# Layer 0 attention lookup: node table split into three bf16 parts, bf16 one-hot, a join step on the Vector engine, and a new stage order

A Trainium2 kernel in raw Bass, reviewed for correctness before it was run.

## The reference

~~~python
import numpy as np
import jax
import jax.numpy as jnp
def _softmax(x, axis=-1):
    return jax.nn.softmax(x, axis=axis)
def _gelu(x):
    return jax.nn.gelu(x, approximate=True)
def _silu(x):
    return jax.nn.silu(x)
def _sigmoid(x):
    return jax.nn.sigmoid(x)
def _layernorm(x, axis=-1, eps=1e-05):
    m = jnp.mean(x, axis=axis, keepdims=True)
    v = jnp.var(x, axis=axis, keepdims=True)
    return (x - m) / jnp.sqrt(v + eps)
def _scatter_add(tgt, idx, src, axis=0):
    return tgt.at[idx].add(src)
def _segment_sum(src, seg, n):
    return jax.ops.segment_sum(src, seg, n)
kernel_name = 'mk_gnn_resnorm_d4_gnn_r8_aa5807'
def setup_inputs(seed: int=0):
    np.random.seed(seed)
    _w = jnp.asarray
    def _rec_inputs():
        import jax
        import jax.numpy as jnp
        _gk = jax.random.key(seed)
        x = -0.0005121 + 1.001 * jax.random.normal(jax.random.fold_in(_gk, 1), (12500, 32), jnp.float32)
        src = jax.random.randint(jax.random.fold_in(_gk, 2), (400000,), 0, 12500, jnp.int32)
        dst = jnp.minimum((12500 * jax.random.uniform(jax.random.fold_in(_gk, 3), (400000,)) ** 2.0).astype(jnp.int32), 99999)
        _o = jnp.argsort(dst, stable=True)
        src = src[_o]
        dst = dst[_o]
        edge_attr_16 = 0.000254156 + 0.999948 * jax.random.normal(jax.random.fold_in(_gk, 12), (400000, 16), jnp.float32)
        edge_attr_2 = jax.random.uniform(jax.random.fold_in(_gk, 13), (400000, 2), jnp.float32, 0.0, 1)
        return (x, src, dst, edge_attr_16, edge_attr_2)
    x, src, dst, edge_attr_16, edge_attr_2 = _rec_inputs()
    def _L0_gnn_setup():
        import jax, jax.numpy as jnp
        import numpy as np
        N_NODES = 12500
        N_EDGES = 200000
        DIM1 = 32
        LEAKY_SLOPE = 0.01
        key = jax.random.key(seed)
        k1, k2, k3, k4 = jax.random.split(key, 4)
        h = jax.random.normal(k1, (N_NODES, DIM1), dtype=jnp.float32)
        attn_w = jax.random.normal(k2, (2 * DIM1,), dtype=jnp.float32) * (1.0 / np.sqrt(2 * DIM1))
        src = jax.random.randint(k3, (N_EDGES,), 0, N_NODES, dtype=jnp.int32)
        dst = jax.random.randint(k4, (N_EDGES,), 0, N_NODES, dtype=jnp.int32)
        return {'h': h, 'attn_w': attn_w, 'src': src, 'dst': dst}
    _L0_gnn_all = _L0_gnn_setup()
    _L0_gnn_in = {k: v for k, v in _L0_gnn_all.items() if k in ('attn_w',)}
    del _L0_gnn_all
    def _L1_gnn_setup():
        import jax, jax.numpy as jnp
        import numpy as np
        N_NODES = 6250
        N_EDGES = 100000
        NODE_D, EDGE_D = (32, 16)
        FLOW_IN, FLOW_H, FLOW_OUT = (2 * NODE_D + EDGE_D, 64, 64)
        NODE_H, NODE_OUT = (64, 32)
        def _mlp(h, W1, b1, W2, b2):
            h = jax.nn.relu(h @ W1 + b1)
            return h @ W2 + b2
        key = jax.random.key(seed)
        ks = jax.random.split(key, 8)
        return {'x': jax.random.normal(ks[0], (N_NODES, NODE_D), dtype=jnp.float32), 'edge_index': jax.random.randint(ks[1], (2, N_EDGES), 0, N_NODES, dtype=jnp.int64), 'edge_attr': jax.random.normal(ks[2], (N_EDGES, EDGE_D), dtype=jnp.float32), 'Wf1': jax.random.normal(ks[3], (FLOW_IN, FLOW_H), dtype=jnp.float32) * (1.0 / np.sqrt(FLOW_IN)), 'bf1': jnp.zeros((FLOW_H,), dtype=jnp.float32), 'Wf2': jax.random.normal(ks[4], (FLOW_H, FLOW_OUT), dtype=jnp.float32) * (1.0 / np.sqrt(FLOW_H)), 'bf2': jnp.zeros((FLOW_OUT,), dtype=jnp.float32), 'Wn1': jax.random.normal(ks[5], (FLOW_OUT, NODE_H), dtype=jnp.float32) * (1.0 / np.sqrt(FLOW_OUT)), 'bn1': jnp.zeros((NODE_H,), dtype=jnp.float32), 'Wn2': jax.random.normal(ks[6], (NODE_H, NODE_OUT), dtype=jnp.float32) * (1.0 / np.sqrt(NODE_H)), 'bn2': jnp.zeros((NODE_OUT,), dtype=jnp.float32)}
    _L1_gnn_all = _L1_gnn_setup()
    _L1_gnn_in = {k: v for k, v in _L1_gnn_all.items() if k in ('Wf1', 'bf1', 'Wf2', 'bf2', 'Wn1', 'bn1', 'Wn2', 'bn2')}
    del _L1_gnn_all
    def _L2_gnn_setup():
        import jax, jax.numpy as jnp
        import numpy as np
        import itertools
        N = 12500
        E = 200000
        DIM = 2
        K = 5
        K_TOT = K ** DIM
        IS_OPEN = True
        M_IN = 32
        M_OUT = 32
        S = 2 ** DIM
        def spline_basis_deg1(pseudo):
            scale = K - 1 if IS_OPEN else K
            p = pseudo * scale
            lo_f = jnp.floor(p)
            frac = p - lo_f
            lo = lo_f.astype(jnp.int32)
            strides = [K ** d for d in range(DIM)]
            bases, idxs = ([], [])
            for s in itertools.product((0, 1), repeat=DIM):
                b = jnp.ones(p.shape[0], p.dtype)
                flat = jnp.zeros(p.shape[0], jnp.int32)
                for d, sd in enumerate(s):
                    b = b * (frac[:, d] if sd else 1.0 - frac[:, d])
                    i = lo[:, d] + sd
                    i = jnp.clip(i, 0, K - 1) if IS_OPEN else jnp.mod(i, K)
                    flat = flat + i * strides[d]
                bases.append(b)
                idxs.append(flat)
            return (jnp.stack(bases, axis=1), jnp.stack(idxs, axis=1))
        key = jax.random.key(seed)
        k1, k2, k3, k4, k5, k6 = jax.random.split(key, 6)
        x = jax.random.normal(k1, (N, M_IN), dtype=jnp.float32)
        edge_index = jax.random.randint(k2, (2, E), 0, N, dtype=jnp.int64)
        pseudo = jax.random.uniform(k3, (E, DIM), dtype=jnp.float32)
        bound = 1.0 / np.sqrt(M_IN * K_TOT)
        weight = jax.random.uniform(k4, (K_TOT, M_IN, M_OUT), jnp.float32, -bound, bound)
        root_weight = jax.random.uniform(k5, (M_IN, M_OUT), jnp.float32, -bound, bound)
        bias = jax.random.uniform(k6, (M_OUT,), jnp.float32, -bound, bound)
        return {'x': x, 'edge_index': edge_index, 'pseudo': pseudo, 'weight': weight, 'root_weight': root_weight, 'bias': bias}
    _L2_gnn_all = _L2_gnn_setup()
    _L2_gnn_in = {k: v for k, v in _L2_gnn_all.items() if k in ('weight', 'root_weight', 'bias')}
    del _L2_gnn_all
    def _L3_gnn_setup():
        import jax, jax.numpy as jnp
        import numpy as np
        N = 12500
        E = 200000
        F_IN = 32
        F_OUT = 32
        key = jax.random.key(seed)
        k1, k2, k3, k4, k5 = jax.random.split(key, 5)
        x = jax.random.normal(k1, (N, F_IN), dtype=jnp.float32)
        edge_src = jax.random.randint(k2, (E,), 0, N, dtype=jnp.int32)
        edge_dst = jax.random.randint(k3, (E,), 0, N, dtype=jnp.int32)
        bound = 1.0 / np.sqrt(2 * F_IN)
        W = jax.random.uniform(k4, (2 * F_IN, F_OUT), minval=-bound, maxval=bound, dtype=jnp.float32)
        b = jax.random.uniform(k5, (F_OUT,), minval=-bound, maxval=bound, dtype=jnp.float32)
        return {'x': x, 'W': W, 'b': b, 'edge_src': edge_src, 'edge_dst': edge_dst}
    _L3_gnn_all = _L3_gnn_setup()
    _L3_gnn_in = {k: v for k, v in _L3_gnn_all.items() if k in ('W', 'b')}
    del _L3_gnn_all
    return {'x': x, 'src': src, 'dst': dst, 'edge_attr_16': edge_attr_16, 'edge_attr_2': edge_attr_2, 'L0_gnn_attn_w': _L0_gnn_in['attn_w'], 'L1_gnn_Wf1': _L1_gnn_in['Wf1'], 'L1_gnn_bf1': _L1_gnn_in['bf1'], 'L1_gnn_Wf2': _L1_gnn_in['Wf2'], 'L1_gnn_bf2': _L1_gnn_in['bf2'], 'L1_gnn_Wn1': _L1_gnn_in['Wn1'], 'L1_gnn_bn1': _L1_gnn_in['bn1'], 'L1_gnn_Wn2': _L1_gnn_in['Wn2'], 'L1_gnn_bn2': _L1_gnn_in['bn2'], 'L2_gnn_weight': _L2_gnn_in['weight'], 'L2_gnn_root_weight': _L2_gnn_in['root_weight'], 'L2_gnn_bias': _L2_gnn_in['bias'], 'L3_gnn_W': _L3_gnn_in['W'], 'L3_gnn_b': _L3_gnn_in['b']}
def reference(x, src, dst, edge_attr_16, edge_attr_2, L0_gnn_attn_w, L1_gnn_Wf1, L1_gnn_bf1, L1_gnn_Wf2, L1_gnn_bf2, L1_gnn_Wn1, L1_gnn_bn1, L1_gnn_Wn2, L1_gnn_bn2, L2_gnn_weight, L2_gnn_root_weight, L2_gnn_bias, L3_gnn_W, L3_gnn_b):
    import jax
    import jax.numpy as jnp
    def _L0_gnn_ref(h, attn_w, src, dst):
        import jax, jax.numpy as jnp
        import numpy as np
        N_NODES = 12500
        N_EDGES = 200000
        DIM1 = 32
        LEAKY_SLOPE = 0.01
        N, d = h.shape
        s_src = h @ attn_w[:d]
        s_dst = h @ attn_w[d:]
        e = s_src[src] + s_dst[dst]
        e = jnp.where(e >= 0, e, LEAKY_SLOPE * e)
        m = jax.ops.segment_max(e, dst, num_segments=N)
        ex = jnp.exp(e - m[dst])
        denom = jax.ops.segment_sum(ex, dst, num_segments=N)
        alpha = ex / denom[dst]
        out = jax.ops.segment_sum(h[src] * alpha[:, None], dst, num_segments=N)
        return out
    def _L1_gnn_ref(x, edge_index, edge_attr, Wf1, bf1, Wf2, bf2, Wn1, bn1, Wn2, bn2):
        import jax, jax.numpy as jnp
        import numpy as np
        N_NODES = 6250
        N_EDGES = 100000
        NODE_D, EDGE_D = (32, 16)
        FLOW_IN, FLOW_H, FLOW_OUT = (2 * NODE_D + EDGE_D, 64, 64)
        NODE_H, NODE_OUT = (64, 32)
        def _mlp(h, W1, b1, W2, b2):
            h = jax.nn.relu(h @ W1 + b1)
            return h @ W2 + b2
        past, future = (edge_index[0], edge_index[1])
        x_p = x[past]
        x_f = x[future]
        flow_fwd = jnp.concatenate([x_f, x_p, edge_attr], axis=1)
        flow_bwd = jnp.concatenate([x_p, x_f, edge_attr], axis=1)
        flow_total_in = jnp.concatenate([flow_fwd, flow_bwd], axis=0)
        flow_processed = _mlp(flow_total_in, Wf1, bf1, Wf2, bf2)
        dest = jnp.concatenate([future, past], axis=0)
        flow_total = jax.ops.segment_sum(flow_processed, dest, num_segments=x.shape[0])
        return _mlp(flow_total, Wn1, bn1, Wn2, bn2)
    def _L2_gnn_ref(x, edge_index, pseudo, weight, root_weight, bias):
        import jax, jax.numpy as jnp
        import numpy as np
        import itertools
        N = 12500
        E = 200000
        DIM = 2
        K = 5
        K_TOT = K ** DIM
        IS_OPEN = True
        M_IN = 32
        M_OUT = 32
        S = 2 ** DIM
        def spline_basis_deg1(pseudo):
            scale = K - 1 if IS_OPEN else K
            p = pseudo * scale
            lo_f = jnp.floor(p)
            frac = p - lo_f
            lo = lo_f.astype(jnp.int32)
            strides = [K ** d for d in range(DIM)]
            bases, idxs = ([], [])
            for s in itertools.product((0, 1), repeat=DIM):
                b = jnp.ones(p.shape[0], p.dtype)
                flat = jnp.zeros(p.shape[0], jnp.int32)
                for d, sd in enumerate(s):
                    b = b * (frac[:, d] if sd else 1.0 - frac[:, d])
                    i = lo[:, d] + sd
                    i = jnp.clip(i, 0, K - 1) if IS_OPEN else jnp.mod(i, K)
                    flat = flat + i * strides[d]
                bases.append(b)
                idxs.append(flat)
            return (jnp.stack(bases, axis=1), jnp.stack(idxs, axis=1))
        n = x.shape[0]
        row, col = (edge_index[0], edge_index[1])
        basis, idx = spline_basis_deg1(pseudo)
        x_j = x[col]
        h = jnp.zeros((n * K_TOT, x.shape[1]), dtype=x.dtype)
        for s in range(S):
            keys = row * K_TOT + idx[:, s]
            h = h + jax.ops.segment_sum(basis[:, s, None] * x_j, keys, num_segments=n * K_TOT)
        h = h.reshape(n, K_TOT, x.shape[1])
        out = jnp.einsum('nki,kio->no', h, weight)
        deg = jax.ops.segment_sum(jnp.ones(row.shape[0], x.dtype), row, num_segments=n)
        out = out / jnp.clip(deg, 1.0)[:, None]
        out = out + x @ root_weight + bias
        return out
    def _L3_gnn_ref(x, W, b, edge_src, edge_dst):
        import jax, jax.numpy as jnp
        import numpy as np
        N = 12500
        E = 200000
        F_IN = 32
        F_OUT = 32
        n = x.shape[0]
        msgs = x[edge_src]
        summed = jax.ops.segment_sum(msgs, edge_dst, num_segments=n)
        cnt = jax.ops.segment_sum(jnp.ones_like(edge_dst, dtype=x.dtype), edge_dst, num_segments=n)
        neigh_mean = summed / jnp.maximum(cnt, 1.0)[:, None]
        h = jnp.concatenate([x, neigh_mean], axis=1)
        return jax.nn.relu(h @ W + b)
    edge_index = jnp.stack([src, dst])
    x = _layernorm(x + _L0_gnn_ref(x, L0_gnn_attn_w, src, dst), axis=-1)
    x = _layernorm(x + _L1_gnn_ref(x, edge_index, edge_attr_16, L1_gnn_Wf1, L1_gnn_bf1, L1_gnn_Wf2, L1_gnn_bf2, L1_gnn_Wn1, L1_gnn_bn1, L1_gnn_Wn2, L1_gnn_bn2), axis=-1)
    x = _layernorm(x + _L2_gnn_ref(x, edge_index, edge_attr_2, L2_gnn_weight, L2_gnn_root_weight, L2_gnn_bias), axis=-1)
    x = _layernorm(x + _L3_gnn_ref(x, L3_gnn_W, L3_gnn_b, src, dst), axis=-1)
    return x
_drawn_inputs = setup_inputs
def setup_inputs(seed=0):
    import zlib
    import numpy as np
    out = dict(_drawn_inputs(seed))
    spreads = {'L1_gnn_bf1': (0.0, 0.1),
     'L1_gnn_bf2': (0.0, 0.1),
     'L1_gnn_bn1': (0.0, 2.0),
     'L1_gnn_bn2': (0.0, 0.8)}
    factors = {'edge_attr_2': 5.095, 'L2_gnn_weight': 2.685, 'L2_gnn_bias': 2.895}
    for name, (base, spread) in spreads.items():
        noise = np.random.default_rng([zlib.crc32(name.encode()), seed]).standard_normal(out[name].shape)
        drawn = base * np.exp(spread * noise) if base else spread * noise
        out[name] = jnp.asarray(drawn.astype(out[name].dtype))
    for name, factor in factors.items():
        out[name] = (out[name] * factor).astype(out[name].dtype)
    return out
~~~

## The kernel before

This version passed the check below.

Parts that the change does not touch are left out, as marked.

~~~python
from contextlib import ExitStack
import numpy as np
import concourse.bass as bass
from concourse import mybir
F32 = mybir.dt.float32
I32 = mybir.dt.int32
I16 = mybir.dt.int16
ALU = mybir.AluOpType
ACT = mybir.ActivationFunctionType
AX = mybir.AxisListType.X
P = 128
N = 12500
E = 400000
D = 32
NB = -(-N // P)
NP = NB * P
TPC = 4
CE = P * TPC
RING = 4
PAIR = 2
CH = -(-E // (CE * RING * PAIR)) * RING * PAIR
TB = PAIR * TPC
CB = CH // PAIR
EP = CH * CE
IT = CH // RING
EA = 16
FH = 64
HW = FH + 1
KS = 5
DUMP = NP
TR = NP + P
BIG = 1.0e30
SLOPE = 0.01
EPS = 1e-5
LAG = 2
GB = 7
NS = NB // GB
RG = 112
NG = CH // RG
VW = 256
def build(nc, t):
    with ExitStack() as top:
        of_layer = []
        def sbuf(ctx, name, shape, dt=F32):
            return ctx.enter_context(nc.sbuf_tensor(name, shape, dt))
        def psum(ctx, name, cols):
            return ctx.enter_context(nc.psum_tensor(name, [P, cols], F32))
        def sem(ctx, name):
            handle = nc.alloc_semaphore(name=name)
# ... lines 50 to 61 left out
        ranges_dram = nc.dram_tensor("ranges_dram", (CH, 4), I32, kind="Internal").ap()
        x_gathered = nc.dram_tensor("x_gathered", (CH, P, TPC * D), F32, kind="Internal").ap()
        flow_rows = nc.dram_tensor("flow_rows", (NP, 2 * FH), F32, kind="Internal").ap()
        flow_sums = [nc.dram_tensor(f"flow_sums{j}", (TR, HW), F32, kind="Internal").ap() for j in range(TPC)]
        spline_sums = [nc.dram_tensor(f"spline_sums{j}", (TR, D), F32, kind="Internal").ap() for j in range(TPC)]
        x3_rows = nc.dram_tensor("x3_rows", (NP, D), F32, kind="Internal").ap()
# ... lines 68 to 73 left out
        X = sbuf(top, "X", [P, NB, D])
# ... lines 75 to 93 left out
        def further_blocks(eng, r, visit, signal=None, value=None):
            first, last = visit_regs[eng.engine][r]
            with eng.If_lt(first, last):
# ... lines 97 to 101 left out
                with eng.Fori(begin + 1, end + 1) as b:
                    eng.reg_add(visits_seen[eng.engine], visits_seen[eng.engine], 1)
                    visit(b, eng.snap(visits_seen[eng.engine]))
        def cols(tensor, c, n):
            return tensor[:, bass.ds(c * n, n)]
        def one_hot_T(out, dst_row, b):
# ... lines 108 to 119 left out
        def add_to_block(b, width, sums):
            a = acc[:, bass.ds(b, 1), 0:width].rearrange("p o f -> p (o f)")
            return nc.vector.tensor_tensor(a, a, sums, ALU.add)
        def add_further(r, c, width, on, ps_x, x_ready, x_done, x_added, added):
            def visit(b, k):
                one_hot(on[:, r, :, :], c, b).then_inc(x_ready, 1)
                nc.vector.wait_ge(x_done, k)
                nc.vector.reg_add(visits_added, visits_added, 1)
                add_to_block(b, width, ps_x[:, 0:width]).then_inc(x_added, 1)
                nc.vector.wait_ge(x_added, nc.vector.snap(visits_added))
            further_blocks(nc.vector, r, visit, added, c + 3)
        def read_further(r, onT, dst_row, x_ready, x_done, got, value):
            def visit(b, k):
                one_hot_T(onT[:, r % 2, :], dst_row[:, r, :], b).then_inc(x_ready, 1)
                nc.vector.wait_ge(x_done, k)
            further_blocks(nc.vector, r, visit, got, value)
        def same_src(out, src_row, src_col):
            return nc.vector.tensor_tensor(out, src_row.rearrange("q (p j) -> q j p", j=TPC),
                                           src_col.unsqueeze(2).to_broadcast([P, TPC, P]), ALU.is_equal)
        with ExitStack() as ctx:
# ... lines 140 to 149 left out
            with nc.Block() as block:
# ... lines 151 to 180 left out
                def _(dve):
                    dve.memset(lh[:], 0.0)
                    dve.wait_ge(loaded, 16 * NG)
                    dve.tensor_copy(dst_col[:], dst_int[:].rearrange("p c j -> p (c j)"))
                    dve.tensor_reduce(low[:], dst_int[:], AX, ALU.min).then_inc(minmax, 1)
                    dve.tensor_reduce(high[:], dst_int[:], AX, ALU.max).then_inc(minmax, 1)
                    for g in range(NG):
                        for k, op in enumerate((ALU.min, ALU.max)):
                            dve.wait_ge(turned, 2 * g + k + 1)
                            dve.tensor_reduce(lh[0:RG, g, k:k + 1], ps[k][0:RG, 0:P], AX,
                                              op).then_inc(reduced, 1)
                    dve.wait_ge(reduced, 2 * NG)
                    dve.tensor_copy(lh_int[:], lh[:]).then_inc(as_int, 1)
                    dve.wait_ge(as_int, 1)
                    dve.tensor_single_scalar(lh_int[:], lh_int[:], P.bit_length() - 1,
                                             ALU.arith_shift_right).then_inc(as_int, 1)
                @block.tensor
                def _(pe):
                    pe.wait_ge(consts, 5)
                    pe.wait_ge(minmax, 2)
                    for g in range(NG):
                        for k, v in enumerate((low, high)):
                            if g:
                                pe.wait_ge(reduced, 2 * (g - 1) + k + 1)
                            pe.transpose(ps[k][0:RG, 0:P], v[:, g * RG:(g + 1) * RG],
                                         ident[:]).then_inc(turned, 1)
        with ExitStack() as layer0:
            s_src = sbuf(layer0, "s_src", [P, CH * TPC])
            s_max = sbuf(layer0, "s_max", [P, NB])
            att = sbuf(layer0, "att", [P, NB, 2])
            w_att = sbuf(layer0, "w_att", [P, 2 * D])
            with ExitStack() as ctx:
                idx = sbuf(ctx, "idx_a", [P, RING, TPC], I32)
                rows = sbuf(ctx, "rows_a", [P, RING, TPC, D])
                dst_row = sbuf(ctx, "dst_row_a", [P, RING, CE], I32)
                xw = sbuf(ctx, "xw", [P, 2, TPC, D])
                s_col = sbuf(ctx, "s_col", [P, RING, TPC])
                mask = sbuf(ctx, "mask", [P, 2, CE])
                masked = sbuf(ctx, "masked", [P, CE])
                top_s = sbuf(ctx, "top_s", [P, 2])
                ps = [psum(ctx, f"ps_s{k}", CE) for k in range(2)]
                w_loaded = sem(ctx, "w_loaded")
                idx_in, rows_in, src_in, kept = (sems(ctx, n) for n in ("a_idx_in", "a_rows_in", "a_src_in", "a_kept"))
                ready, used, weighed, logit = (sem(ctx, n) for n in ("a_ready", "a_used", "a_weighed", "a_logit"))
                spread, masked_ok, max_ok, folded = (sem(ctx, n) for n in ("a_spread", "a_masked", "a_max", "a_folded"))
                extra, tick = sem(ctx, "a_extra"), sem(ctx, "a_tick")
                with nc.Block() as block:
                    @block.sync
                    def _(sp):
                        sp.dma_start(w_att[:], t["L0_gnn_attn_w"].partition_broadcast(P)).then_inc(w_loaded, 16)
                        def load(c, u, r):
# ... lines 232 to 236 left out
                            sp.dma_start(idx[:, r, :], src_chunks[c]).then_inc(idx_in[r], 16)
                            sp.dma_start(dst_row[:, r, :], dst_rows[c].to_broadcast([P, CE])).then_inc(src_in[r], 16)
                        staggered(sp, (0, load))
                        for r in range(RING):
# ... lines 241 to 265 left out
                    def _(dve):
                        dve.reg_mov(visits_seen[dve.engine], 0)
                        dve.sem_inc(folded, 2)
                        dve.memset(s_max[:], -BIG).then_inc(ready, 1)
                        dve.wait_ge(ready, 1)
                        dve.wait_ge(w_loaded, 16)
# ... lines 272 to 279 left out
                        def fold(b):
                            m = s_max[:, bass.ds(b, 1)]
                            return dve.tensor_tensor(m, m, top_s[:, 0:1], ALU.max)
                        def weigh(c, u, r):
                            dve.wait_ge(rows_in[r], came(u, TPC))
                            dve.tensor_tensor(xw[:, r % 2, :, :], rows[:, r, :, :],
                                              w_att[:, 0:D].unsqueeze(1).to_broadcast([P, TPC, D]),
                                              ALU.mult).then_inc(weighed, 1)
                            load_range(dve, c, r)
                            dve.wait_ge(src_in[r], came(u, 1))
                            mask_out(r, first_block(dve, r)).then_inc(masked_ok, 1)
                            dve.wait_ge(weighed, c + 1)
                            dve.tensor_reduce(s_col[:, r, :], xw[:, r % 2, :, :], AX, ALU.add).then_inc(logit, 1)
                        def maxima(c, u, r):
                            dve.wait_ge(logit, c + 1)
# ... lines 295 to 301 left out
                            def visit(b, k):
                                dve.wait_ge(ready, c + 2)
                                mask_out(r, b).then_inc(extra, 1)
                                dve.reg_add(visits_added, visits_added, 1)
                                dve.wait_ge(extra, dve.snap(visits_added))
                                went_on(dve, dve_went_on)
                                take_max(r).then_inc(extra, 1)
                                dve.reg_add(visits_added, visits_added, 1)
                                dve.wait_ge(extra, dve.snap(visits_added))
                                fold(b).then_inc(extra, 1)
                                dve.reg_add(visits_added, visits_added, 1)
                                dve.wait_ge(extra, dve.snap(visits_added))
                            further_blocks(dve, r, visit)
                            dve.wait_ge(ready, c + 2)
                            dve.sem_inc(folded, 1)
                            dve.sem_inc(used, 1)
                        dve.reg_mov(visits_added, 0)
                        staggered(dve, (0, weigh), (1, maxima))
            with ExitStack() as ctx:
                xw = sbuf(ctx, "xw_n", [P, NB, D])
                lin = sbuf(ctx, "lin", [P, NB])
                step = sem(ctx, "att_step")
                with nc.Block() as block:
                    @block.vector
                    def _(dve):
                        dve.tensor_tensor(xw[:], X[:], w_att[:, D:2 * D].unsqueeze(1).to_broadcast([P, NB, D]),
                                          ALU.mult).then_inc(step, 1)
                        dve.memset(acc[:], 0.0)
                        dve.wait_ge(step, 1)
                        dve.tensor_reduce(att[:, :, 0], xw[:], AX, ALU.add).then_inc(step, 1)
                        dve.wait_ge(step, 2)
                        dve.tensor_tensor(lin[:], s_max[:], att[:, :, 0], ALU.add).then_inc(step, 1)
                        dve.wait_ge(step, 3)
                        dve.scalar_tensor_tensor(out=att[:, :, 1], in0=lin[:], scalar=SLOPE, in1=lin[:],
                                                 op0=ALU.mult, op1=ALU.max)
            with ExitStack() as ctx:
                rows = sbuf(ctx, "rows_b", [P, RING, TB, D])
                dst_row = sbuf(ctx, "dst_row_b", [P, RING, PAIR * CE], I32)
                pair_ranges = sbuf(ctx, "pair_ranges", [1, CB * 4], I32)
                onT = sbuf(ctx, "onT_b", [P, 2, PAIR * CE])
                on = sbuf(ctx, "on_b", [P, RING, TB, P])
                lin = sbuf(ctx, "lin_b", [P, 2, TB])
                logits = sbuf(ctx, "logits", [P, 2, TB])
                shifted = sbuf(ctx, "shifted", [P, 2, TB])
                H = sbuf(ctx, "H_b", [P, RING, TB, D + 1])
                ps_g = [psum(ctx, f"ps_gb{k}", 512) for k in range(2)]
                ps_s = [psum(ctx, f"ps_sb{k}", 512) for k in range(2)]
                ps_x = psum(ctx, "ps_xb", 512)
                rows_in, dst_in = sems(ctx, "b_rows_in"), sems(ctx, "b_dst_in")
                dst_used, pair_ok = sem(ctx, "b_dst_used"), sem(ctx, "b_pair")
                names = ("b_onT", "b_on", "b_got", "b_lin", "b_logit", "b_shift", "b_exp", "b_H",
                         "b_sum", "b_added", "b_xr", "b_xd", "b_xa")
                onT_ok, on_ok, got, lin_ok, logit_ok, shift_ok, exp_ok, H_ok, summed, added, x_ready, x_done, \
                    x_added = (sem(ctx, n) for n in names)
                with nc.Block() as block:
                    @block.sync
                    def _(sp):
                        def load_dst(c, u, r):
                            sp.wait_ge(dst_used, c + 1)
                            went_on(sp, sp_went_on)
                            sp.dma_start(dst_row[:, r, :],
                                         dst_pairs[c].to_broadcast([P, PAIR * CE])).then_inc(dst_in[r], 16)
                        def load_rows(c, u, r):
                            if reused(c):
                                sp.wait_ge(H_ok, c - RING + 1)
                                went_on(sp, sp_went_on)
                            sp.dma_start(rows[:, r, :, :].rearrange("p (g j) f -> p g (j f)", g=PAIR),
                                         x_gathered[bass.ds(c * PAIR, PAIR)].rearrange("g p f -> p g f")
                                         ).then_inc(rows_in[r], 16)
                        staggered(sp, (0, load_dst), (0, load_rows), chunks=CB)
                    @block.scalar
                    def _(act):
                        def exponentials(c, u, r):
                            act.wait_ge(shift_ok, c + 1)
                            act.activation(H[:, r, :, D], shifted[:, r % 2, :], ACT.Exp).then_inc(exp_ok, 1)
                        staggered(act, (0, exponentials), chunks=CB)
                    @block.tensor
                    def _(pe):
                        pe.reg_mov(visits_seen[pe.engine], 0)
                        pe.wait_ge(pair_ok, 2)
                        def read(r, b, start):
                            for j in range(TB):
                                last = pe.matmul(ps_g[r % 2][:, 2 * j:2 * j + 2], onT[:, r % 2, j * P:(j + 1) * P],
                                                 att[:, bass.ds(b, 1), :].rearrange("p o f -> p (o f)"),
                                                 start=start and j == 0, stop=True, skip_group_check=True)
                            return last
                        def add_up(out, r):
                            for j in range(TB):
                                last = pe.matmul(out[:, 0:D + 1], on[:, r, j, :], H[:, r, j, :],
                                                 start=j == 0, stop=j == TB - 1)
                            return last
                        def read_nodes(c, u, r):
                            load_range(pe, c, r, pair_ranges)
                            pe.wait_ge(onT_ok, c + 1)
                            read(r, first_block(pe, r), True).then_inc(got, 1)
                            def visit(b, k):
                                pe.wait_ge(x_ready, k)
                                read(r, b, False).then_inc(x_done, 1)
                            further_blocks(pe, r, visit)
                        def sum_first(c, u, r):
                            pe.wait_ge(added, c + 1)
                            pe.wait_ge(on_ok, c + 1)
                            pe.wait_ge(H_ok, c + 1)
                            add_up(ps_s[r % 2], r).then_inc(summed, 1)
                        def sum_further(c, u, r):
                            def visit(b, k):
                                pe.wait_ge(x_ready, k)
                                add_up(ps_x, r).then_inc(x_done, 1)
                            further_blocks(pe, r, visit)
                        staggered(pe, (0, read_nodes), (2, sum_first), (3, sum_further), chunks=CB)
                    @block.vector
                    def _(dve):
                        dve.reg_mov(visits_seen[dve.engine], 0)
                        dve.reg_mov(visits_added, 0)
                        span = ranges[:].rearrange("o (c g k) -> o c g k", g=PAIR, k=4)
                        joint = pair_ranges[:].rearrange("o (c k) -> o c k", k=4)
                        for k, op in enumerate((ALU.min, ALU.max)):
                            dve.tensor_tensor(joint[:, :, k], span[:, :, 0, k], span[:, :, 1, k],
                                              op).then_inc(pair_ok, 1)
                        dve.wait_ge(pair_ok, 2)
                        dve.sem_inc(dst_used, RING)
                        dve.sem_inc(added, 2)
                        def pair(r):
                            return ps_g[r % 2][:, 0:2 * TB].rearrange("p (j k) -> p j k", k=2)
                        def linear(c, u, r):
                            dve.wait_ge(got, c + 1)
                            dve.tensor_tensor(lin[:, r % 2, :], pair(r)[:, :, 0], cols(s_src, c, TB),
                                              ALU.add).then_inc(lin_ok, 1)
                        def by_node(c, u, r):
                            load_range(dve, c, r, pair_ranges)
                            dve.wait_ge(dst_in[r], came(u, 1))
                            one_hot_T(onT[:, r % 2, :], dst_row[:, r, :], first_block(dve, r)).then_inc(onT_ok, 1)
                        def leaky(c, u, r):
                            dve.wait_ge(lin_ok, c + 1)
                            dve.scalar_tensor_tensor(out=logits[:, r % 2, :], in0=lin[:, r % 2, :], scalar=SLOPE,
                                                     in1=lin[:, r % 2, :], op0=ALU.mult,
                                                     op1=ALU.max).then_inc(logit_ok, 1)
                        def by_edge(c, u, r):
                            one_hot(on[:, r, :, :], c, first_block(dve, r)).then_inc(on_ok, 1)
                        def shift(c, u, r):
                            dve.wait_ge(logit_ok, c + 1)
                            dve.tensor_tensor(shifted[:, r % 2, :], logits[:, r % 2, :], pair(r)[:, :, 1],
                                              ALU.subtract).then_inc(shift_ok, 1)
                        def weigh(c, u, r):
                            dve.wait_ge(exp_ok, c + 1)
                            dve.wait_ge(rows_in[r], came(u, 1))
                            dve.tensor_tensor(H[:, r, :, 0:D], rows[:, r, :, :],
                                              H[:, r, :, D:D + 1].to_broadcast([P, TB, D]),
                                              ALU.mult).then_inc(H_ok, 1)
                        def further_nodes(c, u, r):
                            read_further(r, onT, dst_row, x_ready, x_done, got, c + 1)
                            dve.wait_ge(onT_ok, c + 1)
                            dve.sem_inc(dst_used, 1)
                        def add(c, u, r):
                            dve.wait_ge(added, c + 2)
                            dve.wait_ge(summed, c + 1)
                            add_to_block(first_block(dve, r), D + 1, ps_s[r % 2][:, 0:D + 1]).then_inc(added, 1)
                            add_further(r, c, D + 1, on, ps_x, x_ready, x_done, x_added, added)
                        staggered(dve, (1, linear), (0, by_node), (1, leaky), (0, by_edge), (1, shift), (2, weigh),
                                  (0, further_nodes), (3, add), chunks=CB)
        def layernorm_dve(dve, tmp, small, step, v, root_ok, root_from):
            mean, var = small[:, 0, :], small[:, 1, :]
            dve.tensor_reduce(mean, X[:], AX, ALU.add).then_inc(step, 1)
            dve.wait_ge(step, v + 1)
            dve.tensor_scalar(mean, mean, 1.0 / D, None, ALU.mult).then_inc(step, 1)
            dve.wait_ge(step, v + 2)
            dve.tensor_tensor(X[:], X[:], mean.unsqueeze(2).to_broadcast([P, NB, D]), ALU.subtract).then_inc(step, 1)
            dve.wait_ge(step, v + 3)
            dve.tensor_tensor(tmp, X[:], X[:], ALU.mult).then_inc(step, 1)
            dve.wait_ge(step, v + 4)
            dve.tensor_reduce(var, tmp, AX, ALU.add).then_inc(step, 1)
            dve.wait_ge(step, v + 5)
            dve.tensor_scalar(var, var, 1.0 / D, EPS, ALU.mult, ALU.add).then_inc(root_from, 1)
            dve.wait_ge(root_ok, 1)
            dve.reciprocal(var, var).then_inc(step, 1)
            dve.wait_ge(step, v + 6)
            dve.tensor_tensor(X[:], X[:], var.unsqueeze(2).to_broadcast([P, NB, D]), ALU.mult).then_inc(step, 1)
            dve.wait_ge(step, v + 7)
        def layernorm_act(act, small, root_ok, root_from):
            act.wait_ge(root_from, 1)
            act.activation(small[:, 1, :], small[:, 1, :], ACT.Sqrt).then_inc(root_ok, 1)
# ... lines 483 to 488 left out
        with ExitStack() as ctx:
# ... lines 490 to 502 left out
            with nc.Block() as block:
# ... lines 504 to 545 left out
                def _(dve):
                    dve.memset(zero[:], 0.0).then_inc(zero_ok, 1)
                    dve.tensor_scalar(small[:, 0, :], acc[:, :, D], 1e-30, None, ALU.max).then_inc(step, 1)
                    dve.wait_ge(step, 1)
                    dve.reciprocal(small[:, 1, :], small[:, 0, :]).then_inc(step, 1)
                    dve.wait_ge(step, 2)
                    dve.tensor_tensor(tmp[:], acc[:, :, 0:D], small[:, 1, :].unsqueeze(2).to_broadcast([P, NB, D]),
                                      ALU.mult).then_inc(step, 1)
                    dve.wait_ge(step, 3)
                    dve.tensor_tensor(X[:], X[:], tmp[:], ALU.add).then_inc(step, 1)
                    dve.wait_ge(step, 4)
                    layernorm_dve(dve, tmp[:], small, step, 4, root_ok, root_from)
                    dve.memset(acc[:], 0.0)
                    with dve.Fori(0, NS) as k:
                        dve.tensor_copy(xs[:], X[:, bass.ds(k * GB, GB), :]).then_inc(xs_ok, 1)
                        dve.wait_ge(t_ok, k + 1)
                        dve.tensor_copy(xT[:], ps_t[0:D, 0:GB * P]).then_inc(xT_ok, 1)
# ... lines 563 to 566 left out
        with ExitStack() as ctx:
# ... lines 568 to 581 left out
            H = sbuf(ctx, "H_1", [P, RING, TPC, 2, HW])
# ... lines 583 to 596 left out
            with nc.Block() as block:
                @block.sync
                def _(sp):
# ... lines 600 to 607 left out
                    def load(c, u, r):
# ... lines 609 to 613 left out
                        sp.dma_start(idx[:, r, :], src_chunks[c]).then_inc(idx_in[r], 16)
                        sp.dma_start(dst_row[:, r, :], dst_rows[c].to_broadcast([P, CE])).then_inc(edges_in[r], 16)
                        sp.dma_start(attr[:, r, 0:TPC * EA], attr_chunks[c]).then_inc(edges_in[r], 16)
                        sp.dma_start(src_row[:, r, :], src_rows[c].to_broadcast([P, CE])).then_inc(edges_in[r], 16)
                    staggered(sp, (0, load))
                    for j in range(TPC):
# ... lines 620 to 633 left out
                def _(act):
# ... lines 635 to 642 left out
                    def hidden(c, u, r):
                        act.wait_ge(pre_ok, c + 1)
                        act.activation(H[:, r, :, :, 0:FH],
                                       ps_h[r % 2][:].rearrange("p (j h f) -> p j h f", j=TPC, h=2),
                                       ACT.Relu).then_inc(H_ok, 1)
                    act.wait_ge(ones_ok, 2)
                    staggered(act, (0, keep_attrT), (1, give_back), (0, hidden))
                @block.tensor
                def _(pe):
# ... lines 652 to 669 left out
                    def sum_first(c, u, r):
                        pe.wait_ge(added, c + 1)
                        pe.wait_ge(on_ok, c + 1)
                        pe.wait_ge(same_ok, c + 1)
                        pe.wait_ge(H_ok, c + 1)
                        add_up(ps_s[r % 2], r).then_inc(summed, 1)
                        for j in range(TPC):
                            last = pe.matmul(ps_d[r % 2][:, j * HW:(j + 1) * HW], same[:, r, j, :],
                                             H[:, r, j, 1, :], start=True, stop=True)
                        last.then_inc(dsummed, 1)
                    def before_relu(c, u, r):
                        pe.wait_ge(attrT_ok, c + 1)
                        pe.matmul(ps_h[r % 2][:], attrT[:, r % 2, :], w_c[:].rearrange("k j h f -> k (j h f)"),
                                  start=True, stop=True, skip_group_check=True)
                        pe.wait_ge(onT_ok, c + 1)
                        read(r, first_block(pe, r)).then_inc(got, 1)
                        def visit(b, k):
                            pe.wait_ge(x_ready, k)
                            read(r, b).then_inc(x_done, 1)
                        further_blocks(pe, r, visit)
                        pe.wait_ge(rows_in[r], came(u, TPC))
                        pe.matmul(ps_h[r % 2][:], ident[:], rows[:, r, :],
                                  start=False, stop=True, skip_group_check=True).then_inc(pre_ok, 1)
                    def sum_further(c, u, r):
                        def visit(b, k):
                            pe.wait_ge(x_ready, k)
                            add_up(ps_x, r).then_inc(x_done, 1)
                        further_blocks(pe, r, visit)
                    staggered(pe, (0, turn_attr), (1, sum_first), (0, before_relu), (2, sum_further))
                @block.vector
                def _(dve):
# ... lines 701 to 706 left out
                    def one_hots(c, u, r):
                        load_range(dve, c, r)
                        dve.wait_ge(edges_in[r], came(u, 3))
                        dve.wait_ge(got, c + 1)
                        one_hot_T(onT[:, r % 2, :], dst_row[:, r, :], first_block(dve, r)).then_inc(onT_ok, 1)
                        one_hot(on[:, r, :, :], c, first_block(dve, r)).then_inc(on_ok, 1)
                        dve.wait_ge(idx_in[r], came(u, 1))
                        same_src(same[:, r, :, :], src_row[:, r, :], idx[:, r, :]).then_inc(same_ok, 1)
                        dve.tensor_tensor(away[:, r, :], dump_id[:].to_broadcast([P, TPC]), idx[:, r, :],
                                          ALU.subtract).then_inc(away_ok, 1)
                        dve.wait_ge(same_ok, c + 1)
                        dve.tensor_tensor(earlier[:], same[:, r, :, :],
                                          below[:].unsqueeze(1).to_broadcast([P, TPC, P]),
                                          ALU.mult).then_inc(before, 1)
                        dve.wait_ge(before, c + 1)
                        dve.tensor_reduce(repeats[:, r, :], earlier[:], AX, ALU.add).then_inc(counted, 1)
                    def further_nodes(c, u, r):
                        read_further(r, onT, dst_row, x_ready, x_done, got, c + 3)
                    def unique(c, u, r):
                        dve.wait_ge(away_ok, c + 1)
                        dve.wait_ge(counted, c + 1)
                        dve.scalar_tensor_tensor(out=away[:, r, :], in0=repeats[:, r, :], scalar=1.0, in1=away[:, r, :], op0=ALU.min,
                                                 op1=ALU.mult).then_inc(moved, 1)
                        dve.wait_ge(moved, c + 1)
                        dve.wait_ge(drained, c + 1)
                        dve.tensor_tensor(uniq_idx[:, r, :], away[:, r, :], idx[:, r, :], ALU.add).then_inc(uniq_ok, 1)
                        dve.tensor_tensor(cols(uniq, c, TPC), away[:, r, :], idx[:, r, :], ALU.add).then_inc(done, 1)
                    def add(c, u, r):
                        dve.wait_ge(added, c + 2)
                        dve.wait_ge(summed, c + 1)
                        dve.wait_ge(dsummed, c + 1)
                        add_to_block(first_block(dve, r), HW, ps_s[r % 2][:, 0:HW]).then_inc(added, 1)
                        add_further(r, c, HW, on, ps_x, x_ready, x_done, x_added, added)
                    staggered(dve, (0, one_hots), (0, further_nodes), (0, unique), (2, add))
        layer1.close()
        with ExitStack() as ctx:
# ... lines 743 to 763 left out
            with nc.Block() as block:
# ... lines 765 to 806 left out
                def _(dve):
# ... lines 808 to 810 left out
                    for j in range(TPC):
                        dve.wait_ge(part_in[j % 2], 16 * (j // 2 + 1))
                        if j:
                            dve.wait_ge(part_sum, 2 * j)
                            dve.tensor_tensor(deg_src[:], deg_src[:], part[:, j % 2, :, FH], ALU.add).then_inc(part_sum, 1)
                        else:
                            dve.tensor_copy(deg_src[:], part[:, 0, :, FH]).then_inc(part_sum, 1)
                        dve.tensor_tensor(acc[:], acc[:], part[:, j % 2, :, :], ALU.add).then_inc(part_sum, 1)
                    dve.wait_ge(part_sum, 2 * TPC)
                    with dve.Fori(0, NS) as k:
                        dve.tensor_copy(hs[:], acc[:, bass.ds(k * GB, GB), :]).then_inc(hs_ok, 1)
                        dve.wait_ge(t_ok, k + 1)
                        dve.tensor_copy(hT[:], ps_t[0:HW, 0:GB * P]).then_inc(hT_ok, 1)
                        dve.wait_ge(m_ok, k + 1)
                        xb = X[:, bass.ds(k * GB, GB), :]
                        dve.tensor_tensor(xb, xb, ps_m[:, 0:GB * D].rearrange("p (q f) -> p q f", f=D),
                                          ALU.add).then_inc(x_ok, 1)
                    dve.wait_ge(x_ok, NS)
                    layernorm_dve(dve, tmp[:], small, step, 0, root_ok, root_from)
                    dve.memset(acc[:], 0.0)
        clear_semaphores()
        with ExitStack() as ctx:
# ... lines 833 to 846 left out
            U = sbuf(ctx, "U", [P, 2, TPC, KS - 1, D])
# ... lines 848 to 850 left out
            V = sbuf(ctx, "V", [P, TPC, KS, D])
# ... lines 852 to 867 left out
            with nc.Block() as block:
                @block.sync
                def _(sp):
# ... lines 871 to 875 left out
                    def load(c, u, r):
# ... lines 877 to 880 left out
                        sp.dma_start(pseudo[:, r, :], pseudo_chunks[c]).then_inc(edges_in[r], 16)
                        sp.dma_start(dst_row[:, r, :], dst_rows[c].to_broadcast([P, CE])).then_inc(edges_in[r], 16)
                        sp.dma_start(src_row[:, r, :], src_rows[c].to_broadcast([P, CE])).then_inc(edges_in[r], 16)
                    staggered(sp, (0, load))
                    for j in range(TPC):
# ... lines 886 to 920 left out
                def _(pe):
# ... lines 922 to 948 left out
                    def read_nodes(c, u, r):
                        load_range(pe, c, r)
                        pe.wait_ge(onT_ok, c + 1)
                        read(r, first_block(pe, r), True).then_inc(got, 1)
                        def visit(b, k):
                            pe.wait_ge(x_ready, k)
                            read(r, b, False).then_inc(x_done, 1)
                        further_blocks(pe, r, visit)
                    def sum_same(c, u, r):
# ... lines 958 to 966 left out
                def _(dve):
# ... lines 968 to 972 left out
                    def prepare(c, u, r):
                        load_range(dve, c, r)
                        dve.wait_ge(edges_in[r], came(u, 3))
                        dve.tensor_scalar(place[:, r], pseudo[:, r], float(KS - 1), 0.0, ALU.mult,
                                          ALU.max).then_inc(place_ok, 1)
                        one_hot_T(onT[:, r % 2, :], dst_row[:, r, :], first_block(dve, r)).then_inc(onT_ok, 1)
                        dve.wait_ge(place_ok, c * 2 + 1)
                        dve.tensor_scalar(place[:, r], place[:, r], float(KS - 1), None, ALU.min).then_inc(place_ok, 1)
# ... lines 981 to 984 left out
                        dve.tensor_tensor(apart[:, r], place[:, r].unsqueeze(2).to_broadcast([P, TPC * 2, KS]),
                                          knots[:].unsqueeze(1).to_broadcast([P, TPC * 2, KS]),
                                          ALU.subtract).then_inc(apart_ok, 1)
                    def spread(c, u, r):
                        dve.wait_ge(hat_ok, c + 1)
                        dve.wait_ge(got, c + 1)
                        x = ps_g[:, 0:TPC * D].rearrange("p (j f) -> p j f", j=TPC)
                        dve.tensor_tensor(U[:, r % 2], hat[:, r, :, 0, 0:KS - 1].unsqueeze(3)
                                          .to_broadcast([P, TPC, KS - 1, D]),
                                          x.unsqueeze(2).to_broadcast([P, TPC, KS - 1, D]), ALU.mult).then_inc(U_ok, 1)
                        dve.tensor_tensor(U_last[:, r % 2], hat[:, r, :, 0, KS - 1:].to_broadcast([P, TPC, D]), x,
                                          ALU.mult).then_inc(U_ok, 1)
# ... lines 997 to 1240 left out
WEIGHTS = ["L0_gnn_attn_w", "L1_gnn_Wf1", "L1_gnn_bf1", "L1_gnn_Wf2", "L1_gnn_bf2", "L1_gnn_Wn1", "L1_gnn_bn1",
           "L1_gnn_Wn2", "L1_gnn_bn2", "L2_gnn_weight", "L2_gnn_root_weight", "L2_gnn_bias", "L3_gnn_W", "L3_gnn_b"]
def kernel(**inputs):
# ... lines 1244 to 1255 left out
    t = {n: nc.dram_tensor(f"in_{n}", a.shape, mybir.dt.from_np(a.dtype), kind="ExternalInput").ap()
         for n, a in arrays.items()}
    t["out"] = nc.dram_tensor("out_x", (NP, D), F32, kind="ExternalOutput").ap()
# ... lines 1259 to 1262 left out
~~~

## The change

The per-node attention table is read through one-hot matmuls, which ran in fp32. The change stores each fp32 value as three bf16 parts and builds the transposed one-hot in bf16, so the lookup matmuls run on bf16 operands without losing precision. A new stage, `join_parts`, sums the three parts out of PSUM into an fp32 SBUF buffer, and `linear` and `shift` read that buffer. The Vector stages are reordered so that independent work sits between dependent steps.

~~~diff
--- before.py
+++ after.py
@@ -4,8 +4,9 @@
 from concourse import mybir
 F32 = mybir.dt.float32
 I32 = mybir.dt.int32
 I16 = mybir.dt.int16
+BF16 = mybir.dt.bfloat16
 ALU = mybir.AluOpType
 ACT = mybir.ActivationFunctionType
 AX = mybir.AxisListType.X
 P = 128
@@ -206,9 +207,9 @@
                                          ident[:]).then_inc(turned, 1)
         with ExitStack() as layer0:
             s_src = sbuf(layer0, "s_src", [P, CH * TPC])
             s_max = sbuf(layer0, "s_max", [P, NB])
-            att = sbuf(layer0, "att", [P, NB, 2])
+            att = sbuf(layer0, "att", [P, NB, 2, 3], BF16)
             w_att = sbuf(layer0, "w_att", [P, 2 * D])
             with ExitStack() as ctx:
                 idx = sbuf(ctx, "idx_a", [P, RING, TPC], I32)
                 rows = sbuf(ctx, "rows_a", [P, RING, TPC, D])
@@ -319,27 +320,36 @@
                         staggered(dve, (0, weigh), (1, maxima))
             with ExitStack() as ctx:
                 xw = sbuf(ctx, "xw_n", [P, NB, D])
                 lin = sbuf(ctx, "lin", [P, NB])
+                full = sbuf(ctx, "att_full", [P, NB, 2])
                 step = sem(ctx, "att_step")
                 with nc.Block() as block:
                     @block.vector
                     def _(dve):
                         dve.tensor_tensor(xw[:], X[:], w_att[:, D:2 * D].unsqueeze(1).to_broadcast([P, NB, D]),
                                           ALU.mult).then_inc(step, 1)
                         dve.memset(acc[:], 0.0)
                         dve.wait_ge(step, 1)
-                        dve.tensor_reduce(att[:, :, 0], xw[:], AX, ALU.add).then_inc(step, 1)
+                        dve.tensor_reduce(full[:, :, 0], xw[:], AX, ALU.add).then_inc(step, 1)
                         dve.wait_ge(step, 2)
-                        dve.tensor_tensor(lin[:], s_max[:], att[:, :, 0], ALU.add).then_inc(step, 1)
+                        dve.tensor_tensor(lin[:], s_max[:], full[:, :, 0], ALU.add).then_inc(step, 1)
                         dve.wait_ge(step, 3)
-                        dve.scalar_tensor_tensor(out=att[:, :, 1], in0=lin[:], scalar=SLOPE, in1=lin[:],
-                                                 op0=ALU.mult, op1=ALU.max)
+                        dve.scalar_tensor_tensor(out=full[:, :, 1], in0=lin[:], scalar=SLOPE, in1=lin[:],
+                                                 op0=ALU.mult, op1=ALU.max).then_inc(step, 1)
+                        for part in range(3):
+                            dve.wait_ge(step, 4 + 2 * part)
+                            dve.tensor_copy(att[:, :, :, part], full[:]).then_inc(step, 1)
+                            if part < 2:
+                                dve.wait_ge(step, 5 + 2 * part)
+                                dve.tensor_tensor(full[:], full[:], att[:, :, :, part],
+                                                  ALU.subtract).then_inc(step, 1)
             with ExitStack() as ctx:
                 rows = sbuf(ctx, "rows_b", [P, RING, TB, D])
                 dst_row = sbuf(ctx, "dst_row_b", [P, RING, PAIR * CE], I32)
                 pair_ranges = sbuf(ctx, "pair_ranges", [1, CB * 4], I32)
-                onT = sbuf(ctx, "onT_b", [P, 2, PAIR * CE])
+                onT = sbuf(ctx, "onT_b", [P, 2, PAIR * CE], BF16)
+                node_att = sbuf(ctx, "node_att", [P, 2, TB, 2])
                 on = sbuf(ctx, "on_b", [P, RING, TB, P])
                 lin = sbuf(ctx, "lin_b", [P, 2, TB])
                 logits = sbuf(ctx, "logits", [P, 2, TB])
                 shifted = sbuf(ctx, "shifted", [P, 2, TB])
@@ -348,11 +358,11 @@
                 ps_s = [psum(ctx, f"ps_sb{k}", 512) for k in range(2)]
                 ps_x = psum(ctx, "ps_xb", 512)
                 rows_in, dst_in = sems(ctx, "b_rows_in"), sems(ctx, "b_dst_in")
                 dst_used, pair_ok = sem(ctx, "b_dst_used"), sem(ctx, "b_pair")
-                names = ("b_onT", "b_on", "b_got", "b_lin", "b_logit", "b_shift", "b_exp", "b_H",
+                names = ("b_onT", "b_on", "b_got", "b_natt", "b_lin", "b_logit", "b_shift", "b_exp", "b_H",
                          "b_sum", "b_added", "b_xr", "b_xd", "b_xa")
-                onT_ok, on_ok, got, lin_ok, logit_ok, shift_ok, exp_ok, H_ok, summed, added, x_ready, x_done, \
+                onT_ok, on_ok, got, node_att_ok, lin_ok, logit_ok, shift_ok, exp_ok, H_ok, summed, added, x_ready, x_done, \
                     x_added = (sem(ctx, n) for n in names)
                 with nc.Block() as block:
                     @block.sync
                     def _(sp):
@@ -380,10 +390,10 @@
                         pe.reg_mov(visits_seen[pe.engine], 0)
                         pe.wait_ge(pair_ok, 2)
                         def read(r, b, start):
                             for j in range(TB):
-                                last = pe.matmul(ps_g[r % 2][:, 2 * j:2 * j + 2], onT[:, r % 2, j * P:(j + 1) * P],
-                                                 att[:, bass.ds(b, 1), :].rearrange("p o f -> p (o f)"),
+                                last = pe.matmul(ps_g[r % 2][:, 6 * j:6 * j + 6], onT[:, r % 2, j * P:(j + 1) * P],
+                                                 att[:, bass.ds(b, 1), :, :].rearrange("p o k a -> p (o k a)"),
                                                  start=start and j == 0, stop=True, skip_group_check=True)
                             return last
                         def add_up(out, r):
                             for j in range(TB):
@@ -420,13 +430,15 @@
                                               op).then_inc(pair_ok, 1)
                         dve.wait_ge(pair_ok, 2)
                         dve.sem_inc(dst_used, RING)
                         dve.sem_inc(added, 2)
-                        def pair(r):
-                            return ps_g[r % 2][:, 0:2 * TB].rearrange("p (j k) -> p j k", k=2)
+                        def join_parts(c, u, r):
+                            dve.wait_ge(got, c + 1)
+                            dve.tensor_reduce(node_att[:, r % 2], ps_g[r % 2][:, 0:6 * TB].rearrange(
+                                "p (j k a) -> p j k a", k=2, a=3), AX, ALU.add).then_inc(node_att_ok, 1)
                         def linear(c, u, r):
-                            dve.wait_ge(got, c + 1)
-                            dve.tensor_tensor(lin[:, r % 2, :], pair(r)[:, :, 0], cols(s_src, c, TB),
+                            dve.wait_ge(node_att_ok, c + 1)
+                            dve.tensor_tensor(lin[:, r % 2, :], node_att[:, r % 2, :, 0], cols(s_src, c, TB),
                                               ALU.add).then_inc(lin_ok, 1)
                         def by_node(c, u, r):
                             load_range(dve, c, r, pair_ranges)
                             dve.wait_ge(dst_in[r], came(u, 1))
@@ -439,9 +451,9 @@
                         def by_edge(c, u, r):
                             one_hot(on[:, r, :, :], c, first_block(dve, r)).then_inc(on_ok, 1)
                         def shift(c, u, r):
                             dve.wait_ge(logit_ok, c + 1)
-                            dve.tensor_tensor(shifted[:, r % 2, :], logits[:, r % 2, :], pair(r)[:, :, 1],
+                            dve.tensor_tensor(shifted[:, r % 2, :], logits[:, r % 2, :], node_att[:, r % 2, :, 1],
                                               ALU.subtract).then_inc(shift_ok, 1)
                         def weigh(c, u, r):
                             dve.wait_ge(exp_ok, c + 1)
                             dve.wait_ge(rows_in[r], came(u, 1))
@@ -456,10 +468,10 @@
                             dve.wait_ge(added, c + 2)
                             dve.wait_ge(summed, c + 1)
                             add_to_block(first_block(dve, r), D + 1, ps_s[r % 2][:, 0:D + 1]).then_inc(added, 1)
                             add_further(r, c, D + 1, on, ps_x, x_ready, x_done, x_added, added)
-                        staggered(dve, (1, linear), (0, by_node), (1, leaky), (0, by_edge), (1, shift), (2, weigh),
-                                  (0, further_nodes), (3, add), chunks=CB)
+                        staggered(dve, (1, join_parts), (0, by_node), (1, linear), (2, weigh), (1, leaky), (0, by_edge),
+                                  (1, shift), (0, further_nodes), (3, add), chunks=CB)
         def layernorm_dve(dve, tmp, small, step, v, root_ok, root_from):
             mean, var = small[:, 0, :], small[:, 1, :]
             dve.tensor_reduce(mean, X[:], AX, ALU.add).then_inc(step, 1)
             dve.wait_ge(step, v + 1)
~~~

## The check

The check is the build for the chip, then a run in the instruction-level simulator with its race detector on. The run must end, and the outputs must be finite and agree with the reference within bounds. The ways it can end:

A. it passes
B. a data race: two accesses to the same memory (SBUF, PSUM or DRAM) that nothing orders, a PSUM bank conflict among them
C. a semaphore race: a wait that different increments can meet, or an increment or clear that is not ordered with a wait and can change what the wait sees
D. deadlock or hang: instructions wait on each other for ever, whether the build finds the cycle, the simulator stops, or the run times out
E. NaN or inf turns up in an output or on the way
F. wrong values: finite, but they differ from the reference by more than the check allows
G. a read of memory that was never written or still holds another tile's data, or an access out of bounds
H. the build refuses the kernel: no space, an operand or instruction that the hardware rules do not allow, or a check of the builder such as low-precision accumulation
I. the chip stops the program with an error

## The review, before the run

**Split of the table.** `step` reaches 4 after the `scalar_tensor_tensor`, which now carries an increment.
- Part 0 waits 4, copies (5), waits 5 and subtracts (6).
- Part 1 waits 6, copies (7), waits 7 and subtracts (8).
- Part 2 waits 8 and copies (9).

Each wait matches the increment just before it, so both the reads of `full` and its in-place update are ordered. All of `att` is written. The last copy has no wait behind it, but the old last write in this Block had none either, and the next Block read it safely.

**Numerics.** Three bf16 parts of 8 significant bits each cover fp32's 24 bits, and both subtractions are exact. A one-hot of 0 and 1 is exact in bf16, and the products accumulate in fp32 PSUM. `tensor_reduce` writes fp32 `node_att`, so nothing accumulates in low precision. Nodes without edges hold about -1e28, which is within bf16 range, and zero times it stays finite.

**Matmul shapes.** Both operands are now bf16. `att[:, bass.ds(b, 1), :, :]` flattens to 6 contiguous columns, and its offset of 12·b bytes is a multiple of 2. Eight edge groups take `6 * j:6 * j + 6`, 48 of the 512 columns in one bank. Only j = 0 of the first block has `start`. The other groups find their bits clear and overwrite, and further blocks add. By the Trainium skill's PSUM page that is the allowed idiom for groups in disjoint columns. `join_parts` reads exactly 0:48 as (8, 2, 3) and writes (8, 2).

**`ps_g` reuse.** PE writes bank c%2 for chunk c after `onT_ok` reaches c+1, which `by_node(c)` raises at Vector step c. The last reader of that bank is `join_parts(c-2)` at step c-1, and `linear(c-2)` waits for its `node_att_ok` in that same step. This is tighter than before, when `shift` still read PSUM later in the step. Further blocks finish before the join because each visit waits `x_done`.

**`onT` reuse.** `by_node(c)` overwrites the buffer of chunk c-2. `join_parts(c-1)` precedes it and waits `got >= c`, the guard that `linear` used to give. Moving `linear` behind `by_node` is therefore safe.

**`node_att`.** There are two slots. Chunk c is written, then read by `linear` and `shift`, all at step c+1. The slot is written again at step c+3 by the same engine. Both reads follow the wait on `node_att_ok`.

**`weigh` moved earlier.** At step c it handles chunk c-2, whose `shift` ran at step c-1, so `exp_ok` can arrive. Its rows need only `H_ok` from chunk c-6. `shifted` for chunk c-2 has been read by ScalarE before `shift(c)` at step c+1, because `weigh(c-2)` waited `exp_ok`. H slot c%4 was last read by PE for chunk c-4, and `add(c-4)` waited for that at step c-1.

**Deadlock.** At each step PE runs read, first sum, then further sum. Vector still runs `further_nodes(c)` before `add(c-3)`, so the shared `x_ready`/`x_done` numbering is unchanged. `weigh(c-2)` comes before `add(c-3)`, so PE's `sum_first(c-2)` is not starved.

**Registers.** `by_node` still loads the block range before `by_edge` uses it. `add(c)` at step c+3 comes before the reload at step c+4.

**Space and names.** `onT` shrinks from 8 KiB to 4 KiB per partition. `att` grows by 392 bytes, `full` takes 784 bytes in an earlier scope, and `node_att` takes 128. The semaphore tuple has 14 names and 14 targets in matching order. Counts reach about 394, since CB = 392.

**Least trust.** The body of `one_hot_T`, which is not shown, deserves the least trust. It now writes bf16 from an int32 comparison. It returns one Vector instruction whose 0/1 result converts exactly, so only an unusual operand rule could refuse it. The mixed fp32/bf16 subtract is the second such place.

Chances: A 0.90, B 0.02, C 0.01, D 0.01, E 0.01, F 0.02, G 0.005, H 0.02, I 0.005.

Forecast: A.

## The result

The version passed the check.

## Why

The version before the change passed, and so did this one. No run with a part left out is shown, so what follows rests on the code and those two passes. Every slip named below is not run.

Step c of the Vector list means chunk c-s for an entry `(s, stage)`. The body of `staggered` is left out, but both versions use it.

**The split.** `scalar_tensor_tensor` now ends in `.then_inc(step, 1)`, which brings `step` to 4. The copies then wait for 4, 6 and 8, and the subtractions for 5 and 7. Each wait equals the count after the instruction just before it, so `full` is never rewritten under a copy or read half written. Without that new increment, `step` would stay at 3 and the first wait, for 4, would never be met.

**The numbers.** Each part takes off the leading bits and the residual is formed in fp32, so three 8-bit significands cover 24 bits. A one-hot of 0 and 1 is exact in bf16, and sums form in fp32 PSUM. A node without edges has -1e30 in `s_max`, and the slope of 0.01 makes it about -1e28, which is finite in bf16. Two parts would leave residuals of up to about 2^-17 of the value. Whether the check would tolerate that is not settled.

**Eight groups in one bank.** `6 * j:6 * j + 6` gives disjoint columns 0 to 47. `start=start and j == 0` marks only the first matmul. By the Trainium skill, page "PSUM — Partial Sum Buffer", that clears the bank's bits and the other seven groups then overwrite clear columns. With `start` on every j, each group would clear the bits of those before it. A further block would then overwrite their first-block values with what it read, which is zero for an edge whose node is in the first block, instead of adding.

**`ps_g` against the Tensor engine.** The last reader of bank c%2 is `join_parts(c-2)`, at step c-1. `linear(c-2)` waits for its `node_att_ok` in that step. `by_node(c)` raises `onT_ok` to c+1 only at step c, and the Tensor engine waits for that before it writes the bank. Further-block reads of chunk c-2 ended earlier, because each visit in `read_further` waits for `x_done`.

**The new order.** `join_parts` stands before `linear`, and `linear` waits for its signal on the same engine. In the other order the Vector engine would wait for an increment it had yet to issue.

`weigh` now comes before `shift` in a step, which is safe because it handles chunk c-2. That chunk's `shift` ran at step c-1, so ScalarE can raise `exp_ok`. With offset 1 and the same position, `weigh` would wait for `exp_ok`, while ScalarE would wait for a `shift_ok` still to be raised later in that step.

**`node_att`.** It has two slots. `join_parts(c-1)` reuses the slot of chunk c-3. `leaky(c-3)` waited for that chunk's `lin_ok`, and `weigh(c-3)`, at step c-1, waited for an `exp_ok` that follows its `shift_ok`. Both old reads had therefore completed.

**Not settled.** The last copy into `att` has no wait behind it, and it reads `full`, whose space is freed at the end of the scope. The old last write, which read `lin`, had the same form and passed. The end of the Block may order it. The body of `one_hot_T` is also left out, and that of `further_blocks` in part. The build accepted the bf16 output and the fp32/bf16 subtraction.

## On a chip

The pass does not show chip timing or any gain in speed from bf16 operands, and no chip run is shown. The Trainium skill, page "VectorE: DVE Perf Modes", says that back-to-back Vector instructions can read stale data without a semaphore. In the changed code each such read has a wait.

## The review in hindsight

The forecast was right. The deciding steps were counting `step` from 4 to 9 against each wait, and giving every reordered stage its chunk number at step c. That showed `weigh` on chunk c-2 ahead of `shift` on chunk c-1, and `join_parts(c-2)` done before `by_node(c)` frees the Tensor engine to rewrite the bank.

One argument named a stronger guard than is needed. For `onT` the review relied on `join_parts(c-1)` waiting `got >= c` ahead of `by_node(c)`. The buffer being overwritten is that of chunk c-2, and `join_parts(c-2)` at step c-1 already waited `got >= c-1`. The conclusion holds either way.

The review also did not mention that the last copy reads `full`, which the next scope may reuse. It covered only the write to `att`. The same argument from the old version covers both, as far as the check goes.

## What to carry to other kernels

When stages of a software pipeline are reordered, write down which chunk each stage handles in one step, and check that the increments each wait needs come, directly or through another engine, from an earlier step or an earlier place in the list. Check too that each buffer's last reader still finishes before its next writer. When a value is split into narrow parts, add up the significand bits, check the largest magnitude against the narrow type's range, and check where the parts are summed. When matmul groups that share a PSUM bank and quadrant grow wider, check again that their columns are disjoint and that no later matmul clears the written bits while another group there still has to accumulate.
